# A change to a kernel

A Trainium2 kernel in raw Bass. Each change is traced through the code before it is run; then its result is given, and at the end why.

## The inputs

From the reference program:

~~~python
kernel_name = 'mk_macaron_d1_jaxref_r8_3975e0'
_drawn_inputs = setup_inputs
def setup_inputs(seed: int=0):
    np.random.seed(seed)
    _w = jnp.asarray
    def _L0_attn_setup():
        import jax, jax.numpy as jnp
        import numpy as np
        HEADS = 16
        KV_HEADS = 4
        DIM_HEAD = 128
        DIM = 256
        ROPE_BASE = 10000.0
        def rotate_half(t):
            t1, t2 = jnp.split(t, 2, axis=-1)
            return jnp.concatenate((-t2, t1), axis=-1)
        def apply_rotary(t, cos, sin):
            return t * cos + rotate_half(t) * sin
        key = jax.random.key(seed)
        ks = jax.random.split(key, 6)
        b, n = (4, 128)
        s = 1.0 / np.sqrt(DIM)
        x = jax.random.normal(ks[0], (b, n, DIM), dtype=jnp.float32)
        Wq = jax.random.normal(ks[1], (DIM, HEADS * DIM_HEAD), dtype=jnp.float32) * s
        Wk = jax.random.normal(ks[2], (DIM, KV_HEADS * DIM_HEAD), dtype=jnp.float32) * s
        Wv = jax.random.normal(ks[3], (DIM, KV_HEADS * DIM_HEAD), dtype=jnp.float32) * s
        Wo = jax.random.normal(ks[4], (HEADS * DIM_HEAD, DIM), dtype=jnp.float32) * s
        head_scale = 1.0 + 0.02 * jax.random.normal(ks[5], (1, HEADS, 1, 1), dtype=jnp.float32)
        return {'x': x, 'Wq': Wq, 'Wk': Wk, 'Wv': Wv, 'Wo': Wo, 'head_scale': head_scale}
    _L0_attn_in = _L0_attn_setup()
    def _L0_ffn_setup():
        import jax, jax.numpy as jnp
        import numpy as np
        D_MODEL = 256
        D_EXPERT = 1024
        EPS = 1e-08
        def ternary_quant(w):
            scale = jnp.mean(jnp.abs(w)) + EPS
            q = jnp.clip(jnp.round(w / scale), -1.0, 1.0) * scale
            return w + jax.lax.stop_gradient(q - w)
        key = jax.random.key(seed)
        k_x, k_up, k_gate, k_down = jax.random.split(key, 4)
        std_in = 1.0 / np.sqrt(D_MODEL)
        std_exp = 1.0 / np.sqrt(D_EXPERT)
        return {'x': jax.random.normal(k_x, (4, 256, D_MODEL), dtype=jnp.float32), 'W_up': jax.random.normal(k_up, (D_EXPERT, D_MODEL), dtype=jnp.float32) * std_in, 'W_gate': jax.random.normal(k_gate, (D_EXPERT, D_MODEL), dtype=jnp.float32) * std_in, 'W_down': jax.random.normal(k_down, (D_MODEL, D_EXPERT), dtype=jnp.float32) * std_exp}
    _L0_ffn_in = _L0_ffn_setup()
    _d = {'L0_attn_x': _L0_attn_in['x'], 'L0_attn_Wq': _L0_attn_in['Wq'], 'L0_attn_Wk': _L0_attn_in['Wk'], 'L0_attn_Wv': _L0_attn_in['Wv'], 'L0_attn_Wo': _L0_attn_in['Wo'], 'L0_attn_head_scale': _L0_attn_in['head_scale'], 'L0_ffn_W_up': _L0_ffn_in['W_up'], 'L0_ffn_W_gate': _L0_ffn_in['W_gate'], 'L0_ffn_W_down': _L0_ffn_in['W_down']}
    _x0 = _d['L0_attn_x']
    _d['L0_attn_x'] = jax.random.normal(jax.random.fold_in(jax.random.key(seed), 1), (16, 256, 256), dtype=_x0.dtype)
    del _x0
    return _d
def setup_inputs(seed=0):
    import zlib
    import numpy as np
    out = dict(_drawn_inputs(seed))
    spreads = {}
    factors = {}
    for name, (base, spread) in spreads.items():
        noise = np.random.default_rng([zlib.crc32(name.encode()), seed]).standard_normal(out[name].shape)
        drawn = base * np.exp(spread * noise) if base else spread * noise
        out[name] = jnp.asarray(drawn.astype(out[name].dtype))
    for name, factor in factors.items():
        out[name] = (out[name] * factor).astype(out[name].dtype)
    return out
~~~

## The kernel

This version passes the check below. Parts that the changes do not touch are left out, as marked.

~~~python
from contextlib import ExitStack
import numpy as np
import concourse.bass as bass
from concourse import mybir
F32 = mybir.dt.float32
F16 = mybir.dt.float16
ALU = mybir.AluOpType
ACT = mybir.ActivationFunctionType
AX = mybir.AxisListType
BATCH, SEQ, D = 16, 256, 256
HEADS, KV, DH = 16, 4, 128
E = 1024
TOK = BATCH * SEQ
P = 128
DC = D // P
FC = E // P
TILE = 512
TILES = TOK // TILE
SUB = TILE // P
# ... lines 20 to 30 left out
def program(nc, x, wq, wk, wv, wo, hscale, wu, wg, wd, cos_t, sin_t, out):
    ctx = ExitStack()
    with ctx:
        def sb(name, shape, dt):
            return ctx.enter_context(nc.sbuf_tensor(name, shape, dt))
        def pb(name):
            return ctx.enter_context(nc.psum_tensor(name, [P, 512], F32))
        def sem(name):
            return ctx.enter_context(nc.semaphore(name))
        X = sb("X", [P, TOK // P * D], F32)
# ... lines 41 to 51 left out
        ARENA = sb("ARENA", [P, 8192], F32)
        RQ, RO = ARENA[:, 0:4096], ARENA[:, 4096:8192]
        OH = ARENA[:, 0:2048].bitcast(F16)
        OL = ARENA[:, 2048:4096].bitcast(F16)
        XN7 = ARENA[:, 4096:5120].rearrange("p (t c s d) -> p t c s d", t=2, c=DC, s=2)
# ... lines 57 to 59 left out
        SCR = sb("SCR", [P, 9216], F32)
        RU, RG, RD = X[:, 4096:6144], X[:, 6144:8192], SCR[:, 4096:6144]
        RK, RV = SCR[:, 7168:8192], SCR[:, 8192:9216]
# ... lines 63 to 65 left out
        SG, H32 = pieces(0, 1024, F32, 2), pieces(1024, 2048, F32, 2)
        HH, HL = pieces(2048, 3072, F16, 4), pieces(3072, 4096, F16, 4)
        XN = SCR[:, 6144:7168].rearrange("p (t c s d) -> p t c s d", t=2, c=DC, s=2)
        M1, M2 = pieces(0, 1024, F32, 2), pieces(1024, 2048, F32, 2)
        QF, KF = pieces(3072, 4096, F32, 2), pieces(4096, 5120, F32, 2)
        VH, VL = (ARENA[:, lo:lo + 512].bitcast(F16).rearrange("p (g n) -> p g n", g=2) for lo in (6656, 7168))
        EX = SCR[:, 5632:7168].rearrange("p (b n) -> p b n", b=2)
        PR = ARENA[:, 5120:6656].bitcast(F16).rearrange("p (b n) -> p b n", b=2)
        PT = SCR[:, 7168:8704].bitcast(F16).rearrange("p (b k n) -> p b k n", b=2, k=12)
        XN2 = SCR[:, 8704:9216].rearrange("p (c s d) -> p c s d", c=DC, s=2)
        COS = sb("COS", [P, 256], F32)
        SIN = sb("SIN", [P, 256], F32)
        ST = sb("ST", [P, 4, 6], F32)
# ... lines 79 to 84 stand in the diff
        PSUMS = sb("PSUMS", [P, 4], F32)
        FSC = sb("FSC", [P, 4], F32)
        FHALF = sb("FHALF", [P, 4], F32)
        FNEG = sb("FNEG", [P, 4], F32)
        FREC = sb("FREC", [P, 4], F32)
# ... lines 90 to 93 left out
        PMAX = sb("PMAX", [P, 16], F32)
        PM4 = sb("PM4", [P, P], F32)
# ... lines 96 to 99 left out
        AFAC = sb("AFAC", [P, 4], F32)
# ... lines 101 to 105 left out
        RS = sb("RS", [P, 2, 4], F32)
# ... lines 107 to 112 left out
        xin = [sem(f"x_in{i}") for i in range(4)]
        ffn_raw = [sem(f"ffn_raw{i}") for i in range(3)]
        attn_raw, hs_in, tab_in = sem("attn_raw"), sem("hs_in"), sem("tab_in")
        consts = sem("consts_ready")
        neghalf = sem("neghalf_ready")
        ones = sem("ones_ready")
        f_part = [sem(f"f_partial{i}") for i in range(3)]
        tern = [sem(f"ternary_ready{i}") for i in range(3)]
        f_tot, f_sc, less = (sem(n) for n in ("f_total", "f_scales", "tern_cmp"))
        a_sc_dve = sem("a_scale_steps")
# ... lines 123 to 130 stand in the diff
                                            "down_done", "y_done", "x_done")} for l in range(2)]
        half_done, out_done = sem("last_sums_half_done"), sem("out_done")
        proj, swap, mul, add, v_hi, v_lo = (
            sem(n) for n in ("proj_done", "rope_swapped", "rope_mul", "rope_add", "v_hi", "v_lo"))
        s_done, mx, ex, rcp, pn = (
            sem(n) for n in ("scores_done", "max_done", "exp_done", "recip_done", "probs_normed"))
        pt_t = [sem(f"probs_turned{i}") for i in range(2)]
        p_hi, p_lo, o_done, oh, ol = (
            sem(n) for n in ("probs_hi", "probs_lo", "o_done", "o_hi", "o_lo"))
        w_done, x2, a_st, a_mv, a_ve, a_rs, a_xn, a_hi, a_lo, a_x = (
            sem("at_" + n) for n in ("wo_done", "x2", "stats", "meanvar", "vareps", "rstd", "xn", "hi", "lo", "turned"))
        xv = x.rearrange("b (t p) d -> p (b t) d", p=P)
        ov = out.rearrange("b (t p) d -> p (b t) d", p=P)
        XV = X[:, :].rearrange("p (j d) -> p j d", d=D)
        def wait(eng, s, value):
            if not isinstance(value, int) or value > 0:
                eng.wait_ge(s, value)
        def wait_alone(eng, s, value):
            if not isinstance(value, int):
                value = eng.to_reg(value)
                eng.wait_ge(consts, 5)
            eng.wait_ge(s, value)
        BLOCKS = ((0, 128), (128, 384))
        flat = lambda a: a[:, :, :].rearrange("p c n -> p (c n)")
# ... lines 155 to 163 stand in the diff
                cut = lambda a: a[:, :, q * 256:(q + 1) * 256]
                return cut(raw.rearrange("p (c e) -> p c e", c=DC)), cut(t)
# ... lines 166 to 181 stand in the diff
            return XXB[:, bass.ds(2 * n, 2), part * 512 + c * SEQ:part * 512 + (c + 1) * SEQ]
        def x_rows(b, part, c, lo=0, size=SEQ):
            return XX[:, bass.ds(b * 1024 + (part * 512 + c * SEQ + lo), size)]
        def batches(eng, body):
            body(0)
            body(1)
            with eng.Fori(2, BATCH) as b:
                body(b)
            body(BATCH)
        def for_tiles(eng, body):
            body(0)
            with eng.Fori(1, TILES) as n:
                body(n)
        block = ctx.enter_context(nc.Block())
        @block.sync
        def _(sp):
# ... lines 198 to 203 left out
            sp.dma_start(RK, wk.rearrange("(c p) e -> p c e", p=P)).then_inc(attn_raw, 16)
            sp.dma_start(RV, wv.rearrange("(c p) e -> p c e", p=P)).then_inc(attn_raw, 16)
            sp.dma_start(RQ, wq.rearrange("(c p) e -> p c e", p=P)).then_inc(attn_raw, 16)
            sp.dma_start(RO, wo.rearrange("(h p) d -> p h d", p=P)).then_inc(attn_raw, 16)
            def turn_norm(q, tile, turned):
                if isinstance(q, int):
                    sp.wait_ge(ln_lo, q)
                else:
                    ready = sp.to_reg(q)
                    sp.wait_ge(consts, 5)
                    sp.wait_ge(ln_lo, ready)
                sp.dma_start_transpose(XX[:, bass.ds(tile * 2048, 2048)].rearrange("p (k n) -> p k n", n=P),
                                       NHL[:, :, :, :].rearrange("p t m n -> p (t m n)")).then_inc(ln_x[turned], 16)
# ... lines 217 to 235 left out
            def batch(b):
                for i in range(PAIRS):
                    if real(b, i, 3):
                        e, par = PAIRS * b + i - 3, (i - 3) % 2
                        if isinstance(e, int):
                            sp.wait_ge(p_lo, e + 1)
                            wait(sp, o_done, e - 1)
# ... lines 243 to 254 left out
            with sp.Fori(0, TILES - 1) as n:
                sp.wait_ge(ff[1]["x_done"], n * SUB + SUB)
                sp.dma_start(ov[:, bass.ds(n * SUB, SUB), :], XV[:, bass.ds(n * SUB, SUB), :]).then_inc(out_done, 16)
            for half in range(2):
                j = TOK // P - SUB + 2 * half
                sp.wait_ge(ff[1]["x_done"], j + 2)
# ... lines 261 to 263 left out
        def _(gp):
            gp.memset(NEGHALF[:, :], -0.5).then_inc(neghalf, 1)
            gp.memset(PMAX[:, :], 0.0).then_inc(consts, 1)
            gp.memset(IDF[:, :], 0.0).then_inc(consts, 1)
            gp.memset(MASK[:, :], 0.0).then_inc(consts, 1)
            gp.wait_ge(consts, 3)
            gp.affine_select(out=IDF[:, :], in_=IDF[:, :], compare_op=ALU.not_equal, fill=1.0, base=0,
                             pattern=[[-1, P]], channel_multiplier=1).then_inc(consts, 1)
            gp.affine_select(out=MASK[:, P:2 * P], in_=MASK[:, P:2 * P], compare_op=ALU.is_ge, fill=MASKED, base=0,
                             pattern=[[-1, P]], channel_multiplier=1).then_inc(consts, 1)
            gp.memset(ONES[:, :], 1.0).then_inc(ones, 1)
            gp.memset(PM4[:, :], 0.0).then_inc(ones, 1)
            def rstd(q):
                wait(gp, ln_xn, 4 * q)
                wait_alone(gp, ln_mv, 4 * q + 4)
# ... lines 279 to 291 stand in the diff
            def rope_add(r, m, dst, scored):
                wait(gp, s_done, scored)
                gp.wait_ge(mul, r + 1)
                gp.tensor_tensor(dst, M1[:, m, :], M2[:, m, :], ALU.add).then_inc(add, 1)
            def rows_rstd(e):
                wait_alone(gp, a_mv, 2 * e + 2)
                gp.tensor_scalar(VE[:, 0:2], MV[:, 0:2, 1], 1.0 / LNS ** 2, EPS / LNS ** 2, ALU.mult, ALU.add).then_inc(a_ve, 1)
                gp.wait_ge(a_ve, e + 1)
                gp.tensor_tensor(RSTD[:, 0:2], VE[:, 0:2], NEGHALF[:, 0:2], ALU.pow).then_inc(a_rs, 1)
            def norm(e, par):
                wait_alone(gp, rcp, e + 1)
                for hh in range(2):
                    for blk, (lo, hi) in enumerate(BLOCKS):
                        c, lo, hi = 2 * hh + blk, 384 * hh + lo, 384 * hh + hi
                        last = gp.tensor_scalar(EX[:, par, lo:hi], EX[:, par, lo:hi], RI[:, par, c:c + 1], PS, ALU.mult, ALU.mult)
                last.then_inc(pn, 1)
            def batch(b):
                for i in range(PAIRS):
# ... lines 310 to 312 left out
                    if real(b, i, 0):
                        if k == 0:
                            if isinstance(b, int) and b + i == 0:
                                gp.wait_ge(ff[0]["down_done"], FC * TILES - 2)
                            rope_add(r - 1, 1 - m, KF[:, g, :], 8 * u - 8)
                        if isinstance(b, int) and b + i == 0:
                            gp.wait_ge(ff[0]["down_done"], FC * TILES)
                        rope_add(r, m, QF[:, i % 2, :], 2 * t - 2)
                    if real(b, i, 2):
                        norm(t - 2, i % 2)
                    if i == 0 and ends(b) is not None:
                        rows_rstd(ends(b))
                    if isinstance(b, int) and (b, i) == (0, 1):
                        rstd(2 * TILES - 1)
# ... lines 327 to 339 stand in the diff
            act.dma_start(COS[:, :], cos_t).then_inc(tab_in, 16)
            act.dma_start(SIN[:, :], sin_t).then_inc(tab_in, 16)
            def first_hi():
# ... lines 343 to 384 stand in the diff
                act.copy(NHL2[:, 0, :], XN2.rearrange("p c s d -> p (c s d)")).then_inc(a_hi, 1)
            act.wait_ge(neghalf, 1)
            act.activation(WARM[:, 0:1], NEGHALF[:, 0:1], ACT.Silu)
            act.wait_ge(ffn_raw[0], 16)
            act.activation(flat(TU), RU, ACT.Abs, accum_out=PSUMS[:, 0:1]).then_inc(f_part[0], 1)
            first_hi()
# ... lines 391 to 401 stand in the diff
                    last = act.copy(M2[d:d + 64, m, :], PJ[m][s:s + 64, :])
                last.then_inc(swap, 1)
            def batch(b):
                for i in range(PAIRS):
                    g, k = divmod(i, 4)
                    u, t = 2 * b + g, PAIRS * b + i
                    if real(b, i, 0):
                        r, m = 5 * u + 1 + k, (5 * g + 1 + k) % 2
                        if k == 0:
                            act.wait_ge(proj, 6 * u + 1)
                            if isinstance(b, int) and b + i == 0:
                                act.wait_ge(ff[0]["hl_done"], FC * TILES - 1)
                            rope_swap(r - 1, 1 - m)
                        act.wait_ge(proj, 6 * u + 2 + k)
                        if isinstance(b, int) and b + i == 0:
                            act.wait_ge(ff[0]["hl_done"], FC * TILES)
# ... lines 418 to 420 left out
                    if real(b, i, 2):
                        e, par = t - 2, i % 2
                        wait(act, p_lo, e - 1)
                        for hh in range(2):
                            act.wait_ge(mx, 2 * e + hh + 1)
                            for blk, (lo, hi) in enumerate(BLOCKS):
                                c = 2 * hh + blk
                                last = act.activation(EX[:, par, 384 * hh + lo:384 * hh + hi], SBK[hh][:, lo:hi], ACT.Exp, bias=NM[:, par, c:c + 1],
                                                      scale=-1.0, accum_out=RS[:, par, c:c + 1])
                            last.then_inc(ex, 1)
                    if real(b, i, 3):
                        e, par = t - 3, (i - 3) % 2
                        act.wait_ge(pn, e + 1)
                        wait(act, pt_t[par], 16 * (4 * b + (i - 3) // 2))
                        act.copy(PR[:, par, 0:768], EX[:, par, :]).then_inc(p_hi, 1)
                    if k == 3 and real(b, i, 0):
                        act.wait_ge(proj, 6 * u + 6)
                        wait(act, o_done, 4 * u - 4)
                        act.mul(VH[:, g, :], RB[:, :], VS).then_inc(v_hi, 1)
                    if real(b, i, 5):
                        e = t - 5
                        act.wait_ge(o_done, e + 1)
                        h = 2 * ((i - 5) % PAIRS) * SEQ
                        act.mul(OH[:, h:h + 2 * SEQ], OB[(i - 5) % 2][:, :], 1.0 / PS).then_inc(oh, 1)
# ... lines 445 to 453 stand in the diff
                for s in range(SUB):
                    pe.wait_ge(ln_xn, s + 1)
                for c in range(DC):
                    for s in range(SUB):
                        last = pe.transpose(TB[c][:, s * P:(s + 1) * P], XN[:, s // 2, c, s % 2, :], IDF[:, :])
                    last.then_inc(ln_t0, 1)
            def keep_warm(times):
                for _ in range(times):
                    pe.matmul(GB[1][:, 0:P], IDF[:, :], IDF[:, :], start=True, stop=True)
            def total(i):
                if i == 0:
                    pe.wait_ge(ones, 1)
# ... lines 466 to 469 left out
            def largest():
                pe.wait_ge(ones, 2)
                pe.wait_ge(a_part, 11)
                pe.transpose(TB[0][:, 0:P], PM4[:, :], IDF[:, :]).then_inc(a_turn, 1)
            def largest_everywhere():
                pe.wait_ge(a_diag, 2)
                pe.matmul(AMAX, ONES[:, :], AMD[:, :], start=True, stop=True).then_inc(a_tot, 1)
            def up(layer, n, f):
# ... lines 478 to 482 left out
                wait(pe, s["silu_done"], j - 1)
# ... lines 484 to 492 left out
                wait(pe, s["h_done"], j - 1)
# ... lines 494 to 498 left out
            def down(layer, n, f):
# ... lines 500 to 502 left out
                if f == 0:
                    wait(pe, s["x_done"], SUB * n - SUB // 2 if not isinstance(n, int) or n > 0 else 0)
# ... lines 505 to 509 left out
                for sub in range(SUB):
                    if f == 0 and sub == SUB // 2:
                        wait(pe, s["x_done"], SUB * n)
# ... lines 513 to 518 left out
                last.then_inc(s["down_done"], 1)
            def pairs(dst, lh, ll, rh, rl, n, start, stop):
                todo = [(l, r, c) for l, r in ((lh, rh), (lh, rl), (ll, rh)) for c in range(n)]
                for x, (l, r, c) in enumerate(todo):
# ... lines 523 to 525 left out
            def project_qk(dst, wh, wl, h0, b):
                for hh in range(2):
                    w = slice((h0 + hh) * DH, (h0 + hh + 1) * DH)
                    last = pairs(dst[:, hh * SEQ:(hh + 1) * SEQ], lambda c: wh[:, c, w], lambda c: wl[:, c, w],
                                 lambda c: x_rows(b, 0, c), lambda c: x_rows(b, 1, c), DC, hh == 0, hh == 1)
                last.then_inc(proj, 1)
            def ffn(layer, n, prev):
                for f in range(FC):
# ... lines 534 to 541 stand in the diff
                        pe.wait_ge(ln_x[1], 16 * (TILES - 1))
                        project_qk(PJ[0], WKH, WKL, 0, 0)
                    if f >= LAG:
                        down(layer, n, f - LAG)
                    elif prev:
                        down(layer, n - 1, f + FC - LAG)
            pe.wait_ge(consts, 5)
            keep_warm(20)
            first_turn()
            total(0)
# ... lines 552 to 569 stand in the diff
                    last = pairs(dst[:, j * 256:(j + 1) * 256], lambda c: x_rows(b, 0, c, j * P, P), lambda c: x_rows(b, 1, c, j * P, P),
                                 lambda c: WVH[:, c, w], lambda c: WVL[:, c, w], DC, j == 0, j == 1)
                last.then_inc(proj, 1)
            def scores(t, i, u):
                pe.wait_ge(add, 5 * u + i % 4 + 2)
                g, kv = i // 4, i % 4 // 2
                for hh in range(2):
                    wait(pe, ex, 2 * t + hh - 1)
                    bk = SBK[hh]
                    for blk, (lo, hi) in enumerate(BLOCKS):
                        last = pe.matmul(bk[:, lo:hi], QF[:, i % 2, hh * SEQ + blk * P:hh * SEQ + (blk + 1) * P],
                                         KF[:, g, kv * SEQ:kv * SEQ + hi - lo], start=blk == 0, stop=blk == 1,
                                         skip_group_check=True)
                    last.then_inc(s_done, 1)
            def values(t, i, u, done):
                g, kv = i // 4, i % 4 // 2
                pe.wait_ge(v_lo, u + 1)
                wait(pe, ol, t - 1)
# ... lines 588 to 598 left out
            def output(b, i):
                pe.wait_ge(ol, PAIRS * (b - 1) + i + 1)
                if i == 0:
                    wait(pe, x2, 2 * (b - 1))
# ... lines 603 to 609 left out
            def batch(b):
                for i in range(PAIRS):
# ... lines 612 to 614 left out
                    if real(b, i, 0):
                        r, m = 5 * u + 1 + k, (5 * g + 1 + k) % 2
                        if k == 0 and (not isinstance(b, int) or b + i > 0):
                            wait(pe, mul, r - 2)
# ... lines 619 to 635 left out
                    if real(b, i, 0) and k == 3:
                        wait(pe, v_lo, u)
                        if isinstance(b, int) and b == 0:
                            pe.wait_ge(ln_x[0], 16 * (TILES - 1))
# ... lines 640 to 651 left out
        def _(ve):
            def stats(q, tile):
                for s in range(SUB):
                    ve.bn_stats(ST[:, s, :], X[:, bass.ds(tile * (SUB * D) + s * D, D)]).then_inc(ln_st, 1)
                for s in range(SUB):
                    wait_alone(ve, ln_st, 4 * q + s + 1)
                    ve.bn_aggr(MV[:, s, :], ST[:, s, :]).then_inc(ln_mv, 1)
            def center(q, tile, rows=XN):
                ve.wait_ge(ln_rs, q + 1)
                if isinstance(q, int) and q == 1:
                    ve.wait_ge(ln_t0, DC)
                else:
                    wait(ve, ln_lo, q - 1)
                for s in range(SUB):
                    ve.tensor_scalar(rows[:, s // 2, :, s % 2, :], X[:, bass.ds(tile * (SUB * D) + s * D, D)].rearrange("p (c d) -> p c d", c=DC),
                                     MV[:, s, 0:1], RSTD[:, s:s + 1], ALU.subtract, ALU.mult).then_inc(ln_xn, 1)
            def first_lo():
                for c in range(DC):
                    ve.wait_ge(ln_xh0, c + 1)
                    ve.tensor_tensor(x_tile(0, 1, c), TB[c][:, :].rearrange("p (t n) -> p t n", t=2), x_tile(0, 0, c),
                                     ALU.subtract).then_inc(ln_xl0, 1)
            def norm_lo(q, rows=XN):
                ve.wait_ge(ln_hi, q)
                ve.tensor_tensor(NHL[:, :, 1, :], rows.rearrange("p t c s d -> p t (c s d)"), NHL[:, :, 0, :],
                                 ALU.subtract).then_inc(ln_lo, 1)
            def residual(layer, tile):
                s = ff[layer]
                last = layer == 1 and isinstance(tile, int) and tile == TILES - 1
                if last:
                    ve.wait_ge(half_done, 1)
                else:
                    ve.wait_ge(s["down_done"], FC * tile + FC)
                for sub in range(SUB):
                    if last and sub == 2:
                        ve.wait_ge(s["down_done"], FC * TILES)
# ... lines 687 to 693 stand in the diff
                    ve.wait_ge(s["silu_done"], j + 1)
                    ve.wait_ge(s["g_done"], j + 1)
# ... lines 696 to 745 stand in the diff
                        ternary_scale(i)
                        ternary_piece(i, 0)
                        if i == 0:
                            first_lo()
                else:
                    for i, q in TERNARY[f]:
# ... lines 752 to 754 left out
            def ternary_piece(i, q):
                raw, t = quarter(i, q)
                ve.tensor_scalar(t, raw, FNEG[:, i:i + 1], None, ALU.is_lt).then_inc(less, 1)
                ve.wait_ge(less, ORDER.index((i, q)) + 1)
                ve.scalar_tensor_tensor(t, raw, FHALF[:, i:i + 1], t, ALU.is_gt, ALU.subtract).then_inc(tern[i], 1)
            def ternary_scale(i):
# ... lines 761 to 768 left out
                if i == 0:
                    ve.reciprocal(FREC[:, 0:1], FSC[:, 0:1]).then_inc(f_sc, 1)
                    ve.wait_ge(f_sc, 2)
                    ve.tensor_scalar(CS[:, :], FREC[:, 0:1], HSC, None, ALU.mult).then_inc(f_sc, 1)
                if i == 1:
                    ve.tensor_tensor(CY0[:, :], FSC[:, 0:1], FSC[:, 1:2], ALU.mult).then_inc(f_sc, 1)
                    ve.wait_ge(f_sc, 5)
                if i == 2:
                    ve.tensor_tensor(CY[:, :], CY0[:, :], FSC[:, 2:3], ALU.mult).then_inc(f_sc, 1)
                    ve.wait_ge(f_sc, 7)
            def diagonal():
                ve.wait_ge(a_turn, 1)
                ve.tensor_reduce(AMC[:, :], TB[0][:, 0:P], AX.X, ALU.max).then_inc(a_diag, 1)
                ve.wait_ge(a_diag, 1)
                ve.tensor_scalar(AMD[:, :], IDF[:, 0:4], AMC[:, 0:1], None, ALU.mult).then_inc(a_diag, 1)
            def scales():
                ve.wait_ge(a_tot, 1)
                ve.tensor_scalar(AMG[:, :], AMAX, WMIN, None, ALU.max).then_inc(a_sc_dve, 1)
                ve.wait_ge(a_sc_dve, 1)
                ve.reciprocal(AREC[:, :], AMG[:, :])
                ve.tensor_tensor(SCQ0[:, :], AMG[:, 0:1], AMG[:, 1:2], ALU.mult)
                ve.tensor_tensor(CW0[:, :], AMG[:, 2:3], AMG[:, 3:4], ALU.mult).then_inc(a_sc_dve, 1)
                ve.wait_ge(a_sc_dve, 2)
                ve.tensor_scalar(SCQ[:, :], SCQ0[:, :], -DH ** -0.5 / (WTOP * LNS * QS) ** 2, None, ALU.mult)
                ve.tensor_scalar(CW[:, :], CW0[:, :], 1.0 / (VS * WTOP * LNS * WTOP), None, ALU.mult)
                ve.tensor_scalar(AFAC[:, :], AREC[:, :], WTOP, None, ALU.mult).then_inc(a_sc, 1)
            ve.wait_ge(xin[0], 16)
            stats(0, 0)
            ve.wait_ge(consts, 5)
            center(0, 0)
            ternary(-1)
# ... lines 800 to 812 stand in the diff
                ve.wait_ge(swap, r + 1)
                two = lambda a: a.rearrange("p (h n) -> p h n", h=2)
                for dst, src, tb in ((M1[:, m, :], PJ[m][:, :], COS), (M2[:, m, :], M2[:, m, :], SIN)):
                    last = ve.tensor_tensor(two(dst), two(src), tb[:, :].unsqueeze(1).to_broadcast([P, 2, SEQ]), ALU.mult)
                last.then_inc(mul, 1)
            def batch(b):
                for i in range(PAIRS):
# ... lines 820 to 839 left out
                    if real(b, i, 6):
                        ve.wait_ge(oh, t - 5)
                        h = 2 * ((i - 6) % PAIRS) * SEQ
                        ve.scalar_tensor_tensor(OL[:, h:h + 2 * SEQ], OB[(i - 6) % 2][:, :], 1.0 / PS, OH[:, h:h + 2 * SEQ],
                                                ALU.mult, ALU.subtract).then_inc(ol, 1)
                    if real(b, i, 2):
                        ve.wait_ge(ex, 2 * e + 2)
                        wait(ve, pn, e - 1)
                        ve.reciprocal(RI[:, par, :], RS[:, par, :]).then_inc(rcp, 1)
                    if real(b, i, 3):
                        ve.wait_ge(p_hi, t - 2)
                        par = (i - 3) % 2
                        ve.tensor_tensor(PR[:, par, 768:1536], EX[:, par, :], PR[:, par, 0:768], ALU.subtract).then_inc(p_lo, 1)
                    if k == 3 and real(b, i, 0):
                        ve.wait_ge(v_hi, u + 1)
                        ve.scalar_tensor_tensor(VL[:, g, :], RB[:, :], VS, VH[:, g, :], ALU.mult, ALU.subtract).then_inc(v_lo, 1)
# ... lines 856 to 863 left out
                    if isinstance(b, int) and (b, i) == (0, 1):
                        ve.wait_ge(ff[0]["x_done"], SUB * TILES)
# ... lines 866 to 868 left out
            def rows_residual(e):
                ve.wait_ge(w_done, e + 1)
                for j in range(2):
                    rows = X[:, bass.ds(e * (2 * D) + j * D, D)]
                    ve.scalar_tensor_tensor(rows, WB[:, j * 256:(j + 1) * 256], CW[:, 0:1], rows, ALU.mult, ALU.add).then_inc(x2, 1)
            def rows_stats(e):
                for j in range(2):
                    wait_alone(ve, x2, 2 * e + j + 1)
                    ve.bn_stats(ST[:, j, :], X[:, bass.ds(e * (2 * D) + j * D, D)]).then_inc(a_st, 1)
                for j in range(2):
                    wait_alone(ve, a_st, 2 * e + j + 1)
                    ve.bn_aggr(MV[:, j, :], ST[:, j, :]).then_inc(a_mv, 1)
            def rows_center(e):
                ve.wait_ge(a_rs, e + 1)
                wait(ve, a_lo, e)
                for j in range(2):
                    ve.tensor_scalar(XN2[:, :, j, :], X[:, bass.ds(e * (2 * D) + j * D, D)].rearrange("p (c d) -> p c d", c=DC),
                                     MV[:, j, 0:1], RSTD[:, j:j + 1], ALU.subtract, ALU.mult).then_inc(a_xn, 1)
            def rows_lo(e):
                ve.wait_ge(a_hi, e + 1)
                ve.tensor_tensor(NHL2[:, 1, :], XN2.rearrange("p c s d -> p (c s d)"), NHL2[:, 0, :],
                                 ALU.subtract).then_inc(a_lo, 1)
            def last_rows(f):
                if f == 1:
                    rows_center(BATCH - 1)
                if f == 3:
                    rows_lo(BATCH - 1)
# ... lines 896 to 904 stand in the diff
    ang = (np.arange(SEQ, dtype=np.float32)[None, :] * inv[:, None]).astype(np.float32)
    c, s = np.cos(ang), np.sin(ang)
    c, s = np.float32(QS) * c.astype(np.float32), np.float32(QS) * s.astype(np.float32)
    return np.concatenate([c, c]), np.concatenate([-s, s])
def kernel(**inputs):
# ... lines 910 to 913 left out
    get = lambda n: np.asarray(inputs[n])
    data = {
        "x": get("L0_attn_x"), "wq": get("L0_attn_Wq"), "wk": get("L0_attn_Wk"), "wv": get("L0_attn_Wv"),
# ... lines 917 to 921 left out
    for name, a in data.items():
        arrays["in_" + name] = np.ascontiguousarray(a)
        args.append(nc.dram_tensor("in_" + name, a.shape, mybir.dt.from_np(a.dtype), kind="ExternalInput").ap())
    args.append(nc.dram_tensor("out", (BATCH, SEQ, D), F32, kind="ExternalOutput").ap())
    program(nc, *args)
    return run(nc, [arrays], core_ids=[0]).results[0]["out"]
~~~

## The check

Each version is built for the chip and then run in the instruction-level simulator with its race detector on. The run must end, and the outputs must be finite and agree with the reference within bounds. A version can fail by a data race, a semaphore race, a deadlock, NaN or inf, wrong values, a read of memory that it has not written, or a refusal by the build. The simulator fills memory that was never written with NaN and refuses most reads of bytes that still belong to an earlier tile. The race detector takes semaphore waits and drains, with what follows from them, as order. Queue order serves between TensorE's matmuls and transposes, except in the row-tile case below; on another engine it does not order a compute instruction's write after an earlier compute instruction's read, whatever the distance. It also counts as data races, when nothing orders them, two engines on one PSUM bank and 32-partition quadrant, reads included; two matmuls from different row tiles of one tiling mode into one bank and quadrant; and two Pool instructions in which different Q7 cores both read or both write the same 16 partitions, the cores being counted from each operand's start partition. A wait on an engine's compute instruction covers its earlier compute instructions. Most reads of SBUF or PSUM bytes last written under another tensor's name are refused, padding included.

## Change 1, to the kernel above

~~~diff
--- before.py
+++ after.py
@@ -79,6 +79,7 @@
         MV = sb("MV", [P, 4, 2], F32)
         VE = sb("VE", [P, 4], F32)
         RSTD = sb("RSTD", [P, 4], F32)
+        NB = sb("NB", [P, 4], F32)
         NEGHALF = sb("NEGHALF", [P, 4], F32)
         WARM = sb("WARM", [P, 2], F32)
         HS = sb("HS", [P, HEADS], F32)
@@ -123,8 +124,8 @@
         hs_mul, a_part, a_tot, a_sc = sem("wo_head_scaled"), sem("a_partial"), sem("a_total"), sem("a_scales")
         a_turn, a_diag = sem("a_partial_turned"), sem("a_diagonal")
         w_hi, w_ready = sem("w_hi"), sem("attn_weights_ready")
-        ln_st, ln_mv, ln_ve, ln_rs, ln_xn, ln_hi, ln_lo = (
-            sem("ln_" + n) for n in ("stats", "meanvar", "vareps", "rstd", "xn", "hi", "lo"))
+        ln_st, ln_mv, ln_ve, ln_rs, ln_nb, ln_xn, ln_hi, ln_lo = (
+            sem("ln_" + n) for n in ("stats", "meanvar", "vareps", "rstd", "bias", "xn", "hi", "lo"))
         ln_x = [sem(f"ln_turned{i}") for i in range(2)]
         ln_t0, ln_xh0, ln_xl0 = (sem("ln_first_" + n) for n in ("turned", "xh", "xl"))
         ff = [{n: sem(f"{n}_{l}") for n in ("u_done", "g_done", "silu_done", "h_done", "hh_done", "hl_done",
@@ -155,9 +156,11 @@
         CUTS = [(RQ, WQH, WQL, 1024, 0), (RK, WKH, WKL, 256, 1), (RV, WVH, WVL, 256, 2), (RO, WOH, WOL, 1024, 3)]
         CUT0 = 4
         LAG = 3
-        TERNARY = {-1: [(0, 0), (1, 0)], 0: [(0, 1), (1, 1)], 1: [(0, 2), (2, 0)], 2: [(1, 2)], 3: [(0, 3), (2, 1)],
-                   4: [(1, 3)], 5: [(2, 2)], 6: [(2, 3)]}
+        TERNARY = {-1: [(0, 0), (1, 0)], 0: [(0, 1), (1, 1), (0, 2)], 1: [(2, 0)], 2: [(2, 1), (1, 2)], 4: [(0, 3), (1, 3)],
+                   5: [(2, 2)], 7: [(2, 3)]}
         ORDER = [q for f in TERNARY for q in TERNARY[f]]
+        MAXIMA = {9: [(1, 0)], 13: [(0, 1)], 15: [(0, 0)], 18: [(2, 0), (3, 0)], 20: [(0, 2)], 21: [(3, 3)], 22: [(0, 3), (3, 1)],
+                  29: [(3, 2)]}
         def quarter(i, q):
             raw, t = ((RU, TU), (RG, TG), (RD, TD))[i]
             if i < 2:
@@ -166,16 +169,22 @@
             return raw[:, q * 512:(q + 1) * 512], flat(t)[:, q * 512:(q + 1) * 512]
         def real(b, i, lag):
             return not isinstance(b, int) or 0 <= PAIRS * b + i - lag < STEPS
-        def ln_jobs(n):
-            if isinstance(n, int) and n == 0:
-                return [(-1, 1, 2, 3, 1, 1)]
-            if isinstance(n, int) and n == TILES - 1:
-                return [(3, 4, 4, 5, 2 * n, n - 1)]
-            return [(3, 4, 4, 5, 2 * n, n + 1), (6, 7, 7, FC, 2 * n + 1, n - 1)]
-        def turned_ahead(n, f0):
-            if isinstance(n, int) and n == 0:
-                return 0, 0
-            return (1, n) if f0 == 3 else (0, n)
+        NORMS = {}
+        def norm_job(q, tile, stats, bias, center, hi, lo):
+            for work, piece in (("stats", stats), ("bias", bias), ("center", center), ("hi", hi), ("lo", lo)):
+                NORMS.setdefault((work, piece), []).append((q, tile))
+        norm_job(1, 1, -1, 1, 2, 3, 3)
+        for n in range(1, TILES):
+            at = FC * n
+            if n < TILES - 1:
+                norm_job(2 * n, n + 1, at, at + 2, at + 3, at + 3, at + 3)
+                norm_job(2 * n + 1, n - 1, at + 4, at + 6, at + 7, at + 9, at + 9)
+            else:
+                norm_job(2 * n, n - 1, at + 3, at + 5, at + 6, at + 6, at + 7)
+        def norms(work, n, f):
+            return NORMS.get((work, FC * n + f), ())
+        def turned_ahead(q):
+            return (q + 1) % 2, q // 2
         def ends(b):
             return None if isinstance(b, int) and not 0 <= b - 2 < BATCH else b - 2
         def x_tile(n, part, c):
@@ -279,13 +288,13 @@
                 gp.tensor_scalar(VE[:, :], MV[:, :, 1], 1.0 / LNS ** 2, EPS / LNS ** 2, ALU.mult, ALU.add).then_inc(ln_ve, 1)
                 gp.wait_ge(ln_ve, q + 1)
                 gp.tensor_tensor(RSTD[:, :], VE[:, :], NEGHALF[:, :], ALU.pow).then_inc(ln_rs, 1)
-            def ffn(layer, n, jobs):
+            def ffn(layer, n):
                 s = ff[layer]
                 for f in range(FC):
                     gp.wait_ge(s["hh_done"], FC * n + f + 1)
                     gp.tensor_tensor(HL[:, f % 4, :], H32[:, f % 2, :], HH[:, f % 4, :], ALU.subtract).then_inc(s["hl_done"], 1)
-                    for f0, _, _, _, q, _ in jobs:
-                        if f == f0:
+                    if layer == 0:
+                        for q, _ in norms("stats", n, f):
                             rstd(q)
                     if layer == 1 and isinstance(n, int) and n == 0 and f == 0:
                         rows_rstd(BATCH - 1)
@@ -327,13 +336,10 @@
             gp.wait_ge(neghalf, 1)
             rstd(0)
             rstd(1)
-            for n in range(CUT0):
-                ffn(0, n, ln_jobs(n))
-            with gp.Fori(CUT0, TILES - 1) as n:
-                ffn(0, n, ln_jobs(n))
-            ffn(0, TILES - 1, ln_jobs(TILES - 1))
+            for n in range(TILES):
+                ffn(0, n)
             batches(gp, batch)
-            for_tiles(gp, lambda n: ffn(1, n, []))
+            for_tiles(gp, lambda n: ffn(1, n))
         @block.scalar
         def _(act):
             act.dma_start(HS[:, :], hscale).then_inc(hs_in, 16)
@@ -343,42 +349,58 @@
                 for c in range(DC):
                     act.wait_ge(ln_t0, c + 1)
                     act.copy(x_tile(0, 0, c), TB[c][:, :].rearrange("p (t n) -> p t n", t=2)).then_inc(ln_xh0, 1)
+            def norm_center(q, tile):
+                act.wait_ge(ln_nb, q)
+                if q == 1:
+                    act.wait_ge(ln_t0, DC)
+                else:
+                    act.wait_ge(ln_lo, q - 1)
+                for s in range(SUB):
+                    act.activation(XN[:, s // 2, :, s % 2, :], X[:, tile * (SUB * D) + s * D:tile * (SUB * D) + (s + 1) * D].rearrange("p (c d) -> p c d", c=DC),
+                                   ACT.Identity, bias=NB[:, s:s + 1], scale=RSTD[:, s:s + 1]).then_inc(ln_xn, 1)
             def norm_hi(q, turned, times, rows=XN):
                 act.wait_ge(ln_xn, 4 * q + 4)
                 wait(act, ln_x[turned], 16 * times)
                 act.copy(NHL[:, :, 0, :], rows.rearrange("p t c s d -> p t (c s d)")).then_inc(ln_hi, 1)
-            def ffn(layer, n, jobs):
+            def high(layer, n, f):
+                s = ff[layer]
+                j = FC * n + f
+                act.wait_ge(s["h_done"], j + 1)
+                wait(act, s["down_done"], j - 3)
+                act.copy(HH[:, f % 4, :], H32[:, f % 2, :]).then_inc(s["hh_done"], 1)
+            def ffn(layer, n):
                 s = ff[layer]
                 for f in range(FC):
                     j = FC * n + f
                     act.wait_ge(s["u_done"], j + 1)
                     wait(act, s["h_done"], j - 1)
                     act.activation(SG[:, f % 2, :], UB[f % 2][:, :], ACT.Silu, scale=SU16[:, 0:1]).then_inc(s["silu_done"], 1)
-                    if layer == 0 and isinstance(n, int) and n + f == 0:
+                    if layer == 0 and n + f == 0:
                         act.wait_ge(ffn_raw[2], 16)
                         act.activation(flat(TD), RD, ACT.Abs, accum_out=PSUMS[:, 2:3]).then_inc(f_part[2], 1)
-                    act.wait_ge(s["h_done"], j + 1)
-                    wait(act, s["down_done"], j - 3)
-                    act.copy(HH[:, f % 4, :], H32[:, f % 2, :]).then_inc(s["hh_done"], 1)
-                    for f0, _, fh, _, q, tile in jobs:
-                        if f == fh:
-                            norm_hi(q, *turned_ahead(n, f0))
+                    high(layer, n, f)
                     if layer == 0:
+                        for q, tile in norms("center", n, f):
+                            norm_center(q, tile)
+                        for q, tile in norms("hi", n, f):
+                            norm_hi(q, *turned_ahead(q))
                         weights(n, f)
                     if layer == 1 and isinstance(n, int) and n == 0 and f == 3:
                         rows_hi(BATCH - 1)
             def weights(n, f):
-                if isinstance(n, int) and n == 1:
-                    if f == 0:
+                h = FC * n + f - 10
+                if 0 <= h < HEADS // 2:
+                    if h == 0:
                         act.wait_ge(hs_in, 16)
                         act.wait_ge(attn_raw, 64)
-                    for h in range(2 * f, 2 * f + 2):
+                    for h in range(2 * h, 2 * h + 2):
                         act.mul(RO[:, h * D:(h + 1) * D], RO[:, h * D:(h + 1) * D], HS[:, h:h + 1]).then_inc(hs_mul, 1)
-                if (not isinstance(n, int) or n >= CUT0) and f in (0, 2, 3, 4):
-                    act.wait_ge(a_sc, 1)
-                    raw, hi, _, size, c = CUTS[(0, 2, 3, 4).index(f)]
-                    cols = bass.ds((n - CUT0) * size, size)
-                    act.mul(flat(hi)[:, cols], raw[:, cols], AFAC[:, c:c + 1]).then_inc(w_hi, 1)
+                for i, piece in enumerate((2, 2, 5, 6)):
+                    if n >= CUT0 and f == piece:
+                        act.wait_ge(a_sc, 1)
+                        raw, hi, _, size, c = CUTS[i]
+                        cols = slice((n - CUT0) * size, (n - CUT0 + 1) * size)
+                        act.mul(flat(hi)[:, cols], raw[:, cols], AFAC[:, c:c + 1]).then_inc(w_hi, 1)
             def rows_hi(e):
                 act.wait_ge(a_xn, 2 * e + 2)
                 wait(act, a_x, 16 * e)
@@ -391,11 +413,8 @@
             act.wait_ge(ffn_raw[1], 16)
             act.activation(flat(TG), RG, ACT.Abs, accum_out=PSUMS[:, 1:2]).then_inc(f_part[1], 1)
             act.wait_ge(f_sc, 1)
-            for n in range(CUT0):
-                ffn(0, n, ln_jobs(n))
-            with act.Fori(CUT0, TILES - 1) as n:
-                ffn(0, n, ln_jobs(n))
-            ffn(0, TILES - 1, ln_jobs(TILES - 1))
+            for n in range(TILES):
+                ffn(0, n)
             def rope_swap(r, m):
                 wait(act, add, r - 1)
                 for d, s in ((0, 64), (64, 0)):
@@ -445,9 +464,9 @@
                     if i == 2 and ends(b) is not None:
                         rows_hi(ends(b))
                     if isinstance(b, int) and (b, i) == (0, 3):
-                        norm_hi(2 * TILES - 1, 0, TILES - 1, XN7)
+                        norm_hi(2 * TILES - 1, *turned_ahead(2 * TILES - 1), XN7)
             batches(act, batch)
-            for_tiles(act, lambda n: ffn(1, n, []))
+            for_tiles(act, lambda n: ffn(1, n))
         @block.tensor
         def _(pe):
             def first_turn():
@@ -534,8 +553,10 @@
                     up(layer, n, f)
                     if layer == 0 and isinstance(n, int) and n + f == 0:
                         total(2)
-                    if layer == 0 and isinstance(n, int) and (n, f) == (CUT0 - 1, FC - 1):
+                    if layer == 0 and (n, f) == (CUT0 - 1, FC - 1):
                         largest()
+                    if layer == 0 and (n, f) == (CUT0, 0):
+                        largest_everywhere()
                     if layer == 0 and isinstance(n, int) and (n, f) == (TILES - 1, FC - 1):
                         pe.wait_ge(w_ready, 4 * len(CUTS))
                         pe.wait_ge(ff[0]["silu_done"], FC * TILES - 1)
@@ -552,18 +573,12 @@
             keep_warm(8)
             total(1)
             ffn(0, 0, False)
-            for n in range(1, CUT0):
+            for n in range(1, TILES):
                 if n == 1:
                     pe.wait_ge(ln_x[1], 16)
                 else:
                     pe.wait_ge(ln_x[0], 16 * (n - 1))
                 ffn(0, n, True)
-            largest_everywhere()
-            with pe.Fori(CUT0, TILES - 1) as n:
-                pe.wait_ge(ln_x[0], 16 * n - 16)
-                ffn(0, n, True)
-            pe.wait_ge(ln_x[0], 16 * (TILES - 2))
-            ffn(0, TILES - 1, True)
             def project_v(dst, b, g):
                 for j in range(2):
                     w = slice(g * 256, g * 256 + 256)
@@ -687,7 +702,10 @@
                     rows = X[:, bass.ds(tile * (SUB * D) + sub * D, D)]
                     ve.scalar_tensor_tensor(rows, YB[sub // 2][:, (sub % 2) * D:(sub % 2 + 1) * D], CY[:, 0:1], rows,
                                             ALU.mult, ALU.add).then_inc(s["x_done"], 1)
-            def ffn(layer, n, jobs, prev):
+            def norm_bias(q):
+                ve.wait_ge(ln_rs, q + 1)
+                ve.scalar_tensor_tensor(NB[:, :], MV[:, :, 0], -1.0, RSTD[:, :], ALU.mult, ALU.mult).then_inc(ln_nb, 1)
+            def ffn(layer, n, prev):
                 s = ff[layer]
                 for f in range(FC):
                     j = FC * n + f
@@ -696,50 +714,46 @@
                     wait(ve, s["hl_done"], j - 1)
                     ve.scalar_tensor_tensor(H32[:, f % 2, :], SG[:, f % 2, :], CS[:, 0:1], GB[f % 2][:, :],
                                             ALU.mult, ALU.mult).then_inc(s["h_done"], 1)
-                    if layer == 0 and isinstance(n, int) and n == 0 and f in TERNARY:
+                    if layer == 0 and n == 0 and f in TERNARY:
                         ternary(f)
                     if layer == 1 and isinstance(n, int) and n == 0:
                         last_rows(f)
-                    if layer == 0 and f == 0 and (not isinstance(n, int) or n > 1):
-                        norm_lo(2 * n - 1)
+                    if layer == 0:
+                        for q, _ in norms("lo", n, f):
+                            norm_lo(q)
                     if f == LAG - 1 and prev:
                         residual(layer, n - 1)
-                    for f0, fc, _, fl, q, tile in jobs:
-                        if f == f0:
-                            if f0 == 6 or isinstance(n, int) and n == TILES - 1:
-                                wait_alone(ve, s["x_done"], SUB * n)
+                    if layer == 0:
+                        for q, tile in norms("stats", n, f):
+                            if tile < n:
+                                ve.wait_ge(s["x_done"], SUB * tile + SUB)
                             stats(q, tile)
-                        if f == fc:
-                            center(q, tile)
-                        if f == fl:
-                            norm_lo(q)
-                    if layer == 0:
+                        for q, _ in norms("bias", n, f):
+                            norm_bias(q)
                         weights(n, f)
             def weights(n, f):
-                if isinstance(n, int):
-                    maxima = {(1, 0): [(1, 0)], (1, 1): [(2, 0)], (1, 4): [(0, 1)], (1, 5): [(0, 0)], (2, 1): [(0, 2), (0, 3)], (2, 5): [(3, 0)],
-                              (3, 1): [(3, 1), (3, 2)], (3, 5): [(3, 3)]}
-                    for w, piece in maxima.get((n, f), ()):
-                        ve.wait_ge(attn_raw, 64)
-                        if w == 3:
-                            ve.wait_ge(hs_mul, 4 * piece + 4)
-                        ve.tensor_reduce(PMAX[:, 4 * piece + w:4 * piece + w + 1], (RQ, RK, RV, RO)[w][:, piece * 1024:(piece + 1) * 1024],
-                                         AX.X, ALU.max, apply_absolute_value=True).then_inc(a_part, 1)
-                    if (n, f) == (CUT0 - 1, 5):
-                        ve.wait_ge(a_part, 10)
-                        ve.wait_ge(ones, 2)
-                        ve.tensor_reduce(PM4[:, 0:4], PMAX[:, :].rearrange("p (j w) -> p w j", w=4), AX.X, ALU.max).then_inc(a_part, 1)
-                    if (n, f) == (CUT0 - 1, 6):
-                        diagonal()
-                    if (n, f) == (CUT0 - 1, 7):
-                        scales()
-                if (not isinstance(n, int) or n >= CUT0) and f in (1, 3, 4, 5):
-                    i = (1, 3, 4, 5).index(f)
-                    raw, hi, lo, size, c = CUTS[i]
-                    cols = bass.ds((n - CUT0) * size, size)
-                    ve.wait_ge(w_hi, (n - CUT0) * len(CUTS) + i + 1)
-                    ve.scalar_tensor_tensor(flat(lo)[:, cols], raw[:, cols], AFAC[:, c:c + 1],
-                                            flat(hi)[:, cols], ALU.mult, ALU.subtract).then_inc(w_ready, 1)
+                piece = FC * n + f
+                for w, part in MAXIMA.get(piece, ()):
+                    ve.wait_ge(attn_raw, 64)
+                    if w == 3:
+                        ve.wait_ge(hs_mul, 4 * part + 4)
+                    ve.tensor_reduce(PMAX[:, 4 * part + w:4 * part + w + 1], (RQ, RK, RV, RO)[w][:, part * 1024:(part + 1) * 1024],
+                                     AX.X, ALU.max, apply_absolute_value=True).then_inc(a_part, 1)
+                if piece == max(MAXIMA):
+                    ve.wait_ge(a_part, 10)
+                    ve.wait_ge(ones, 2)
+                    ve.tensor_reduce(PM4[:, 0:4], PMAX[:, :].rearrange("p (j w) -> p w j", w=4), AX.X, ALU.max).then_inc(a_part, 1)
+                if (n, f) == (CUT0 - 1, FC - 1):
+                    diagonal()
+                if (n, f) == (CUT0, 0):
+                    scales()
+                for i, at in enumerate((2, 5, 6, 7)):
+                    if n >= CUT0 and f == at:
+                        raw, hi, lo, size, c = CUTS[i]
+                        cols = slice((n - CUT0) * size, (n - CUT0 + 1) * size)
+                        ve.wait_ge(w_hi, (n - CUT0) * len(CUTS) + i + 1)
+                        ve.scalar_tensor_tensor(flat(lo)[:, cols], raw[:, cols], AFAC[:, c:c + 1],
+                                                flat(hi)[:, cols], ALU.mult, ALU.subtract).then_inc(w_ready, 1)
             def ternary(f):
                 if f == -1:
                     for i in range(2):
@@ -800,13 +814,10 @@
             ve.wait_ge(xin[1], 16)
             ve.wait_ge(ln_rs, 1)
             stats(1, 1)
-            for n in range(CUT0):
+            for n in range(TILES):
                 if 0 < n < 3:
                     ve.wait_ge(xin[n + 1], 16)
-                ffn(0, n, ln_jobs(n), n > 0)
-            with ve.Fori(CUT0, TILES - 1) as n:
-                ffn(0, n, ln_jobs(n), True)
-            ffn(0, TILES - 1, ln_jobs(TILES - 1), True)
+                ffn(0, n, n > 0)
             ve.wait_ge(tab_in, 32)
             def rope_mul(r, m):
                 wait(ve, add, r - 1)
@@ -896,9 +907,9 @@
             batches(ve, batch)
             rows_residual(BATCH - 1)
             rows_stats(BATCH - 1)
-            ffn(1, 0, [], False)
+            ffn(1, 0, False)
             with ve.Fori(1, TILES) as n:
-                ffn(1, n, [], True)
+                ffn(1, n, True)
             residual(1, TILES - 1)
 def rotary_tables():
     inv = (1.0 / np.float32(10000.0) ** (np.arange(0, DH, 2, dtype=np.float32) / np.float32(DH))).astype(np.float32)
~~~

### Trace

1. Hunks in order.
 - `NB` is a new [P,4] F32 SBUF tensor, and `ln_nb` a new semaphore.
 - `TERNARY` is reordered; `MAXIMA` becomes a table keyed by global piece FC*n+f.
 - `ln_jobs` is replaced by `NORMS`/`norm_job`/`norms`; `turned_ahead` now takes q.
 - gp: layer 0 is unrolled and rstd is placed by "stats" pieces.
 - act: new `norm_center` (reads X, NB, RSTD, writes XN, increments `ln_xn`); `high` is split out; head scaling sits at pieces 10 to 17 and cuts at f 2,2,5,6.
 - pe: `largest_everywhere` moves behind up(0,4,0); loops are unrolled.
 - ve: new `norm_bias`; `center` leaves the tiles; maxima, diagonal, scales and low cuts move.

2. Schedule table, FC=8, TILES=8. q=1: bias 1, center 2, hi 3, lo 3. n=1: q=2 (tile 2) stats 8, bias 10, center/hi/lo 11; q=3 (tile 0) stats 12, bias 14, center 15, hi/lo 17. n=4: q=8 (tile 5) 32,34,35; q=9 (tile 3) 36,38,39, hi/lo 41. n=7: q=14 (tile 6) stats 59, bias 61, center/hi 62, lo 63. q=1's "stats" key −1 is never looked up, but `stats(1, 1)` and gp `rstd(1)` stand alone outside the loop. Every q from 1 to 14 occurs once and in order.

3. `turned_ahead(q)`: q=1 gives (0,0), q=2n gives (1,n), q=2n+1 gives (0,n), q=15 gives (0,7). The old values were (0,0), (1,n), (0,n) and `0, TILES - 1`. They agree, so NHL is rewritten only after the transpose of q−1 has arrived.

4. Does the ACT formula give the same value? `NB = (MV[:, :, 0] * -1.0) * RSTD`, then Identity gives RSTD*x + NB, which is (x−mean)*RSTD. Shapes: XN[:, s//2, :, s%2, :] is [P,2,128], and the X slice rearranged is [P,2,128]. Bias and scale are [P,1] pointers, which the Trainium skill's ScalarE page allows; it also lists identity as a filler of every table set. NB is written by `norm_bias` before any read, since `act.wait_ge(ln_nb, q)` needs the q-th increment and q=1 is the first.

5. Is NB overwritten while ACT still reads it? norm_bias(q) waits `ln_rs` q+1; gp reached that after `wait(gp, ln_xn, 4 * q)`, which means center(q−1) has completed all four slices. RSTD takes the same wait, and center(q−1) itself followed norm_bias(q−1), so that reader is finished too. MV: bn_aggr(q) sits behind a wait on `ln_st` 4q+s+1, an instruction later on ve than norm_bias(q−1), so that read is covered. RAW on MV: ln_rs q+1 follows gp's wait on ln_mv 4q+4. No open pair among the small tensors.

6. XN has a new writer engine. q=1 waits `ln_t0` DC, so PE has turned q=0's rows. Other q wait `ln_lo` q−1; norm_lo(q−1) had waited ln_hi q−1, so both readers are past. norm_hi then waits `ln_xn` 4q+4 on its own engine. norm_lo follows ln_hi. After q=14, ACT writes EX over XN (SCR 5632:7168) only after `mx`, which ve issues behind norm_lo(14).

7. X now has an ACT reader. Arrival: ln_nb is a later ve instruction than the waits on xin and than stats' `ve.wait_ge(s["x_done"], SUB * tile + SUB)`. For q=3, x_done 4 comes from residual(0,0) at piece 10, before piece 12; for q=14, 28 comes from piece 58, before 59. Overwrite: residual of tile 2 comes at piece 26, after norm_lo(2) at piece 11 waited ln_hi 2, behind center(2). Later attention rows follow in the same way.

8. `ln_xn` now counts from ve (q=0 and 15) and ACT (1 to 14). Can a wait be met by the wrong engine? ACT's first increment follows ln_t0, after PE passed values 1 to 4. The visible ve `center` waits ln_rs 16 for q=15, which follows gp's ln_xn 60. The two groups are strictly ordered; no mixed count.

9. Could the schedule block? Piece 3: ACT does high(3), then norm_hi(1); ve does h(3), then norm_lo(1). Center(1) at ACT piece 2 needs bias at ve piece 1, which needs gp's initial rstd(1). Piece 11: center(2) needs bias(2) at 10, which needs gp rstd(2) after hl(8), needing only hh(8). Piece 62: bias(14) at 61 needs gp at 59. PE n=2 waits ln_x[0] 16, q=2, low part at piece 11. PE at (7,7) has issued up(63) before waiting for `w_ready` 16, so ve can reach piece 63. All arrows point backwards.

10. `TERNARY`: all twelve quarters remain. (0,1),(1,1),(0,2) at 0; up needs quarter f//2, so (1,2) done at 2 serves f=4 and (0,3),(1,3) done at 4 serve f=6. For down, (2,1) done at 2 serves PE piece 5, (2,2) done at 5 serves piece 7, (2,3) done at 7 serves piece 9. Down pieces precede none of their producers. `ORDER.index` follows the new table. The sp waits that free RU and RG for X tiles are not printed; (1,3) keeps index 9, and the tern totals stay 4.

11. Maxima: 1+1+1+2+1+1+2+1 = 10, covering RQ and RO parts 0 to 3, RK and RV part 0. PM4 at 29 waits 10 and gives 11. hs_mul: ACT piece 10 does heads 0,1 and piece 17 heads 14,15. `for h in range(2 * h, 2 * h + 2)` evaluates its range before rebinding, so the reuse is harmless. (3,0) at 18 needs 4, (3,3) at 21 needs 16: both supplied earlier.

12. `largest` after up(31), diagonal at ve 31, `largest_everywhere` after up(32) waits a_diag 2, scales at ve 32 waits a_tot. None needs a later PE step. AMAX's bank is in an unprinted line. Could it share UB or GB, now that up(32) comes before it? Previously up(32) followed AMAX with no visible wait for the ve read of it, and YB was accumulating around it; a bank of either kind would have been at fault in a version that passed. The facts favour a separate bank, though the line itself is not seen.

13. Cuts: ACT issues i=0,1 at 2, 2 at 5, 3 at 6; ve reads i=0 at 2, 1 at 5, 2 at 6, 3 at 7, waiting (n−4)*4+i+1. Slices reach 3*1024+1024=4096 and 3*256+256=1024, within the raw arrays. `a_sc` comes from piece 32, before 34. XN7 in RO is written by q=15 after ve's last cut and its w_hi wait.

14. Register cases: layer 1 has a register n on some trips. The new tests start with `layer == 0`, so `norms` and `weights` see only integers. Growth is 16 bytes per partition (padding not shown), and one semaphore.

15. Weighing: no fault found. The riskiest new access is ACT writing XN and reading NB/RSTD, closed by `act.wait_ge(ln_lo, q - 1)`, `act.wait_ge(ln_nb, q)` and gp's `wait(gp, ln_xn, 4 * q)`. Residual doubt lies in AMAX's bank and the unprinted sp waits. The forecast is a pass.

Verdict before the run: it passes the check (chance of passing: 85 in 100).

### Result

The version passed the check. It also gave the right result on a Trainium2 chip.

## Why change 1 passed

A near version deadlocked:

~~~text
DeadlockException: Deadlock detected!
simulate(): machine quiescent with 68 timeline(s) still parked — deadlock:
  core 0 I-101: parked on SemWait { wait: SyncWait { sync_type: semaphore, id: 138, ant_name: Some("ln_lo"), wait_mode: sem_ge_imm, wait_value: Some(14), wait_reg: None }, receive_overhead_ns: 0 }
  core 0 I-1460: parked on SemWait { wait: SyncWait { sync_type: semaphore, id: 171, ant_name: Some("max_done"), wait_mode: sem_ge_imm, wait_value: Some(3), wait_reg: None }, receive_overhead_ns: 8 }
[cut]
~~~

From that version to this one:

~~~diff
--- before.py
+++ after.py
@@ -179,6 +179,7 @@
             if n < TILES - 1:
                 norm_job(2 * n, n + 1, at, at + 2, at + 3, at + 3, at + 3)
-            norm_job(2 * n + 1 if n < TILES - 1 else 2 * n, n - 1, at + 4, at + 6, at + 7, at + 9, at + 9)
-        LAST_NORM = 2 * TILES - 2
+                norm_job(2 * n + 1, n - 1, at + 4, at + 6, at + 7, at + 9, at + 9)
+            else:
+                norm_job(2 * n, n - 1, at + 3, at + 5, at + 6, at + 6, at + 7)
         def norms(work, n, f):
             return NORMS.get((work, FC * n + f), ())
~~~

The easiest place to break is the last trip of the new `NORMS` table. A key is FC*n+f, so layer 0 only looks up pieces 0 to 63; work filed later is silently dropped.

At n = 7, `at` is 56. The near version filed q = 14 with `at + 4, at + 6, at + 7, at + 9, at + 9`: stats 60, bias 62, center 63, hi and lo 65. Piece 65 would need n = 8, so `norm_hi(14)` and `norm_lo(14)` were never emitted. `ln_lo` then gets one increment each for q = 1 to 13 and stops at 13.

The message shows I-101 parked on `ln_lo` for 14. That value is asked for by SP's `sp.wait_ge(ln_lo, q)` at q = 14 and by VectorE's `wait(ve, ln_lo, q - 1)` at q = 15; I-101 is likely one of them. I-1460, on `max_done` for 3, matches ScalarE's `act.wait_ge(mx, 2 * e + hh + 1)` at e = 1, hh = 0, likely downstream.

The passing `norm_job(2 * n, n - 1, at + 3, at + 5, at + 6, at + 6, at + 7)` gives 59, 61, 62, 62, 63. Stats at 59 still follow `residual` of tile 6 at 58. The rule comes from the code; the message confirms it.

The trace in hindsight. Step 2 decided it: it worked out q = 14 as 59, 61, 62 and 63 and counted every q from 1 to 14 once. It noted that the key −1 is not looked up, but did not name the matching danger past piece 63, where the near version fell. Steps 5 to 8 close the new ScalarE accesses by printed waits. Step 12 inferred the bank of `AMAX` from the earlier passing order, and step 10 left the SP waits that free RU and RG unseen; the pass shows the checker met no fault at either, and the chip run gave the right result.

To carry over. When per-trip job lists become a table keyed by a global piece number, compute the last trip's keys against the final piece looked up: an entry past it emits nothing, and a wait on its increment never ends.
